# A change to a kernel

A Trainium2 kernel in raw Bass. Each change is traced through the code before it is run; then its result is given, and at the end why.

## The inputs

From the reference program:

~~~python
kernel_name = 'mk_gnn_ffn_d2_gnn_r32_0a91ad'
~~~

The reference program's inputs, by name, type and shape:

~~~text
x: float32 [3125, 256]
src: int32 [50000]
dst: int32 [50000]
edge_type_16: int32 [50000]
L0_gnn_W_self: float32 [3, 256, 256]
L0_gnn_W_neigh: float32 [3, 256, 256]
L0_gnn_bias: float32 [3, 256]
L0_ffn_gamma: float32 [256]
L0_ffn_beta: float32 [256]
L0_ffn_Wr: float32 [256, 8]
L0_ffn_br: float32 [8]
L0_ffn_W1: float32 [8, 256, 512]
L0_ffn_b1: float32 [8, 512]
L0_ffn_W2: float32 [8, 512, 256]
L0_ffn_b2: float32 [8, 256]
L1_gnn_relvectors: float32 [16, 256]
L1_gnn_w_ih: float32 [768, 256]
L1_gnn_w_hh: float32 [768, 256]
L1_gnn_b_ih: float32 [768]
L1_gnn_b_hh: float32 [768]
L1_ffn_gate_w: float32 [256, 16]
L1_ffn_gate_b: float32 [16]
L1_ffn_w1: float32 [16, 256, 512]
L1_ffn_b1: float32 [16, 512]
L1_ffn_w2: float32 [16, 512, 256]
L1_ffn_b2: float32 [16, 256]
L1_ffn_gamma: float32 [256]
L1_ffn_beta: float32 [256]
~~~

## The kernel

This version passes the check below. Parts that the changes do not touch are left out, as marked.

~~~python
from contextlib import ExitStack
import numpy as np
import concourse.bass as bass
from concourse import mybir
F32 = mybir.dt.float32
F16 = mybir.dt.float16
I32 = mybir.dt.int32
ALU = mybir.AluOpType
ACT = mybir.ActivationFunctionType
AX = mybir.AxisListType
P = 128
N_NODES = 3125
D = 256
KD = D // P
# ... lines 15 to 17 left out
NP = NT * P
LAST = N_NODES - (NT - 1) * P
REL_ROW = -(-LAST // 32) * 32
EROWS = 80
ECOLS = N_EDGES // EROWS
BLOCK = 125
KB = ECOLS // BLOCK
# ... lines 25 to 29 left out
BANKS = 3
# ... lines 31 to 39 left out
KH = HID // P
LAYERS = 3
# ... lines 42 to 49 left out
BANK = 512
# ... lines 51 to 72 left out
        def sem(name):
            self.held.append(self.nc.alloc_semaphore(tag + name))
            return self.held[-1]
        return sem
def at_start(k):
    return isinstance(k, int) and k == 0
def tile_loop(engine, step, n=2, ahead=0, behind=0):
    first = max(1, -(-behind // n))
    whole = (NT - ahead) // n
# ... lines 82 to 92 left out
def rows(t):
    return bass.ds(t * P, P)
def used_rows(t, whole=False):
# ... lines 96 to 104 left out
def build_counts(nc, ins, cst, dr):
    with ExitStack() as ctx:
        sb = lambda n, s, d=F32: ctx.enter_context(nc.sbuf_tensor(n, s, d))
        sem = cst.semaphores.stage("graph_")
        pb = lambda n: ctx.enter_context(nc.psum_tensor(n, [P, BANK], F32))
# ... lines 110 to 125 left out
        first = sb("first", [EROWS, KB])
# ... lines 127 to 142 left out
        ps = [pb(f"ps_counts{i}") for i in range(2 * BANKS)]
# ... lines 144 to 148 left out
        beyond_ready, counted, block_ready, begin_ready = (sem("beyond_ready"), sem("counted"), sem("block_ready"),
                                                           sem("begin_ready"))
# ... lines 151 to 172 left out
        with nc.Block() as block:
            @block.sync
            def _(sp):
# ... lines 176 to 186 left out
                sp.dma_start(dr.x0[N_NODES:NP, :], zeros[0:NP - N_NODES, :]).then_inc(filled, 16)
                sp.wait_ge(filled, 16 * 2)
            @block.gpsimd
            def _(pool):
# ... lines 191 to 230 left out
                nc.gpsimd.memset(cst.counts[:, :, STEPS * WSTEP * WIN:NP], 0.0).then_inc(padded, 1)
            @block.vector
            def _(dve):
# ... lines 234 to 398 left out
                dve.sem_inc(slow_finished, 1)
# ... lines 400 to 408 left out
            def _(pe):
                pe.sem_inc(bank_done, BANKS * 2)
# ... lines 411 to 478 left out
            def _(act):
                act.dma_start(raw[:, 2], ins["edge_type_16"].rearrange("(p e) -> p e", p=EROWS)).then_inc(edge_loaded, 16)
                nc.scalar.preload_act_table(ACT.Copy)
                act.sem_inc(moved, BANKS * 2)
                def step(it, b):
                    for a in range(BANKS):
                        act.wait_ge(bank_done, (it + 2) * BANKS + a + 1)
                        nc.scalar.copy(cst.counts[:, :, bass.ds((it * BANKS + a) * SUB * WIN, SUB * WIN)].rearrange("p s (j n) -> p s j n", j=SUB),
                                       ps[b * BANKS + a][:, 0:SUB * PLACES].rearrange("p (j s n) -> p s j n", j=SUB, n=WIN)).then_inc(moved, 1)
# ... lines 488 to 505 left out
def load_layer(sp, ins, cst, layer):
    for k in range(KD):
        sp.dma_start(cst.layer_weights[:, k, 0:D], ins["L0_gnn_W_self"][layer, rows(k), :]).then_inc(cst.layer_loaded, 16)
        sp.dma_start(cst.layer_weights[:, k, D:2 * D], ins["L0_gnn_W_neigh"][layer, rows(k), :]).then_inc(cst.layer_loaded, 16)
    sp.dma_start(cst.layer_bias, ins["L0_gnn_bias"][layer].partition_broadcast(P)).then_inc(cst.layer_loaded, 16)
def project(nc, ins, cst, dr, layer, source, parts, room, stages, earlier, source_stored):
    norm = layer == 0
    sem = cst.semaphores.stage(f"proj{layer}_")
    weights, bias, w_loaded = cst.layer_weights, cst.layer_bias, cst.layer_loaded
    w_count = 16 * LAYER_LOADS * (layer + 1)
    B = 4
# ... lines 517 to 521 left out
    stored = [sem(f"stored{b}") for b in range(2)]
# ... lines 523 to 530 left out
    def load(sp, t, b, use):
        if source_stored is not None:
            sp.wait_ge(source_stored[b % 2], use * 32 + (b // 2 + 1) * 16)
        sp.dma_start(h[b], source[rows(t), :]).then_inc(h_loaded[b], 16)
    def sync(sp):
        def step(k, b):
            t = k * B + b
            if not past(t + B):
                sp.wait_ge(normed if norm else turned, t + 1)
                if source_stored is not None:
                    sp.sem_inc(row_free, 1)
                load(sp, t + B, b, k + 1)
            sp.wait_ge(own_ready, t + 1)
            sp.dma_start(dr.own[rows(t), :], own[b % 2][:]).then_inc(stored[b % 2], 16)
# ... lines 545 to 597 left out
    def vector(dve):
# ... lines 599 to 604 left out
        def step(k, buf):
# ... lines 606 to 617 left out
            if not early(t - 2):
                dve.wait_ge(stored[b], (k * 2 + buf // 2) * 16)
            nc.vector.tensor_tensor(own[b][:], ps_o[b][:, 0:D], bias, ALU.add).then_inc(own_ready, 1)
        dve.wait_ge(w_loaded, w_count)
        if earlier is not None:
            dve.wait_ge(earlier.lo_ready, NT)
            for b in range(2):
                dve.wait_ge(earlier.stored[b], 16 * uses(b))
# ... lines 626 to 642 left out
    stages.own_ready, stages.lo_ready, stages.stored = own_ready, lo_ready, stored
    return stages
def aggregate(nc, ins, cst, dr, tag, parts, target, room, stages, mine, earlier, following=None, relu=False, residual=None,
              mixture=None, next_layer=None):
    sem = cst.semaphores.stage(tag)
    own, total, out, ps = room.own_in, room.total, room.out, room.ps
    loaded = [sem(f"loaded{b}") for b in range(2)]
    stored = [sem(f"stored{b}") for b in range(2)]
    summed, taken, ready = sem("summed"), sem("taken"), sem("ready")
    if mixture is not None:
        E, router, router_bias, gamma, beta, logit = mixture
        before, inner, xn, xT, stats = room.before, room.inner, room.xn, room.xT, room.stats
        weights, bias, scale, shift = room.router, room.bias, room.scale, room.shift
# ... lines 656 to 663 left out
    def sync(sp):
        def load(t, b):
            sp.dma_start(own[b], dr.own[rows(t), :]).then_inc(loaded[b], 16)
            if residual is not None:
                sp.dma_start(before[b], residual[rows(t), :]).then_inc(loaded[b], 16)
        def store_tokens(u, b):
            sp.wait_ge(normed, u + 1)
            sp.dma_start(dr.tokens[rows(u), :], xn[b][:]).then_inc(tokens_stored[b], 16)
        def step(k, b):
# ... lines 673 to 676 left out
            sp.dma_start(target[rows(t), :], out[b][:]).then_inc(stored[b], 16)
# ... lines 678 to 681 left out
        for b in range(2):
            sp.wait_ge(mine.stored[b], 16)
# ... lines 684 to 686 left out
        if mixture is not None:
            sp.dma_start(weights[:], router.rearrange("(k p) e -> p k e", p=P)).then_inc(w_loaded, 16)
            for to, row in ((bias[:], router_bias), (scale, gamma), (shift, beta)):
                sp.dma_start(to, row.partition_broadcast(P)).then_inc(w_loaded, 16)
        for b in range(2):
            sp.wait_ge(mine.stored[b], 16 * uses(b))
        loop(sp, step)
        if mixture is not None:
            store_tokens(NT - 1, (NT - 1) % 2)
            for b in range(2):
                sp.wait_ge(stored[b], 16 * uses(b))
# ... lines 698 to 754 left out
    def vector(dve):
        def token(u, b, stores):
# ... lines 757 to 765 left out
            nc.vector.tensor_tensor(xn[b][:], inner[b][:], shift, ALU.add).then_inc(normed, 1)
        def keep_logit(u, b):
            dve.wait_ge(scored, u + 1)
            nc.vector.tensor_tensor(tile_of(logit, u), ps_l[b][:, 0:E], bias[:], ALU.add).then_inc(logit_ready, 1)
        def step(k, b):
            t = k * 2 + b
            dve.wait_ge(summed, t + 1)
            if not at_start(k):
                dve.wait_ge(stored[b], k * 16)
# ... lines 775 to 801 left out
        if earlier is not None:
            for b in range(2):
                dve.wait_ge(earlier.stored[b], 16 * uses(b))
        if mixture is not None:
            for b in range(2):
                dve.wait_ge(mine.stored[b], 16 * uses(b))
            dve.sem_inc(logit_ready, 2)
# ... lines 809 to 814 left out
    stages.taken, stages.stored = taken, stored
    return stages
def run_layers(nc, ins, cst, dr, parts, mixture):
    sources, targets = (dr.x0, dr.h1, dr.h2), (dr.h1, dr.h2, dr.x1)
    with ExitStack() as ctx:
        sb = lambda n, s, d=F32: ctx.enter_context(nc.sbuf_tensor("layer_" + n, s, d))
# ... lines 821 to 824 left out
        room.own_in, room.total, room.out = [a[:] for a in pair("own_in", [P, D])], pair("total", [P, D]), pair("out", [P, D])
        room.hn = [a[:] for a in room.total]
        room.before, room.scale, room.shift = cst.layer_rows[0:2], cst.layer_rows[2], cst.layer_rows[3]
        room.inner, room.xn, room.xT = room.rest, room.own, room.hT
        E, odd = mixture[0], cst.layer_rows[4]
        room.stats = [[odd[:, (i * 2 + b) * 10:(i * 2 + b + 1) * 10] for b in range(2)] for i in range(2)]
        room.router, room.bias = odd[:, 40:40 + KD * E].rearrange("p (k e) -> p k e", k=KD), odd[:, 40 + KD * E:40 + (KD + 1) * E]
        room.ps_t, room.ps_n, room.ps_o = bank("ps_t", [P, KD, P]), bank("ps_n", [P, BANK]), bank("ps_o", [P, BANK])
        room.ps = bank("ps", [P, 2 * D])
        projects, sums = [Stages() for _ in range(LAYERS)], [Stages() for _ in range(LAYERS)]
        for layer in range(LAYERS):
            first, last = layer == 0, layer == LAYERS - 1
# ... lines 837 to 869 left out
def tile_ends(nc, engine, plan, experts):
    _, ends = nc.values_load_multi_w_load_instructions(plan.bounds[0:1, experts, 1:2].rearrange("p e c -> p (e c)"),
                                                       engines=[engine.engine], min_val=1, max_val=plan.most)
    return ends
def route(nc, cst, dr, tag, E, logit, plan, expert_weights):
    with ExitStack() as ctx:
        sb = lambda n, s, d=F32: ctx.enter_context(nc.sbuf_tensor(tag + n, s, d))
        sem = cst.semaphores.stage(tag)
        pb = lambda n, s: ctx.enter_context(nc.psum_tensor(tag + n, s, F32))
# ... lines 879 to 886 left out
        chosen = sb("chosen", [P, 2, NT, E])
# ... lines 888 to 892 left out
        ends = sb("ends", [P, E])
# ... lines 894 to 908 left out
        consts, numbered = sem("consts"), sem("numbered")
# ... lines 910 to 912 left out
        with nc.Block(no_gpsimd_drain=True) as block:
# ... lines 914 to 943 left out
            def _(dve):
                dve.wait_ge(consts, 1)
                wide = lambda a: a.unsqueeze(2).to_broadcast([P, NT, E])
                for c in range(2):
# ... lines 948 to 955 left out
                    nc.vector.tensor_tensor(chosen[:, c], key[:], wide(least[:]), ALU.is_equal)
                    dve.drain()
                    if c == 0:
                        nc.vector.scalar_tensor_tensor(logit[:], chosen[:, c], -3e38, logit[:], ALU.mult, ALU.add)
                        dve.drain()
                nc.vector.tensor_tensor(either[:], chosen[:, 0], chosen[:, 1], ALU.add).then_inc(picked, 1)
# ... lines 962 to 974 left out
                nc.vector.tensor_tensor_scan(ends[:], ones[:], tiles[:], 0.0, ALU.mult, ALU.add)
                dve.drain()
                nc.vector.tensor_copy(plan.bounds[:, :, 1], ends[0:1, :])
                nc.vector.tensor_tensor(base[:], ends[:], tiles[:], ALU.subtract)
                dve.drain()
                nc.vector.tensor_copy(plan.bounds[:, :, 0], base[0:1, :]).then_inc(bounds_ready, 1)
                nc.vector.tensor_tensor(upto[:].rearrange("p e t -> p (e t)"), upto[:].rearrange("p e t -> p (e t)"),
                                        ps_sum[:, 0:NT * E], ALU.subtract)
                dve.drain()
                nc.vector.scalar_tensor_tensor(upto[:], base[:].unsqueeze(2).to_broadcast([P, E, NT]), float(P), upto[:],
# ... lines 985 to 990 left out
                for c in range(2):
                    nc.vector.tensor_tensor(chosen[:, c], slot[:], chosen[:, c], ALU.mult)
                dve.drain()
                nc.vector.tensor_reduce(slot_f[:], chosen[:], AX.X, ALU.add)
# ... lines 995 to 1014 left out
                nc.vector.reciprocal(plan.weight[0][:], least[:])
                dve.drain()
                nc.vector.tensor_tensor(plan.weight[1][:], plan.weight[0][:], ratio[:], ALU.mult)
# ... lines 1018 to 1022 left out
                nc.vector.tensor_scalar(second, ps_token[1][:, 0:MT], 0.0, float(NP), ALU.not_equal, ALU.mult)
# ... lines 1024 to 1034 left out
            def _(pool):
# ... lines 1036 to 1043 left out
                iota(spare_row[:], [[0, 1]], 1, 2 * NP - HALF)
                iota(number[:], [[1, P], [0, NT]], 0).then_inc(numbered, 1)
                pool.wait_ge(token_ready, 1)
                for b in range(2):
                    pool.indirect_dma_start(expert_weights.fetched[:, b, :], None, dr.tokens, bass.IndirectOffsetOnAxis(
                        ap=plan.token[:, b:b + 1], axis=0)).then_inc(expert_weights.fetch_done[b], 16)
def open_experts(ctx, nc, cst, tag, experts, w1, w2, b1, buffers, shelf=()):
    weights = Weights()
    sb = lambda n, s: ctx.enter_context(nc.sbuf_tensor(tag + n, s, F32))
    sem = cst.semaphores.stage(tag)
    homes = list(shelf) + [sb(f"rows{b}", [P, KH * D])[:] for b in range(2 * buffers - len(shelf))]
    weights.up = [homes[2 * b].rearrange("p (k h) -> p k h", k=KD) for b in range(buffers)]
    weights.down = [homes[2 * b + 1].rearrange("p (k d) -> p k d", k=KH) for b in range(buffers)]
    weights.b1, weights.b1_rows, weights.b1_loaded = b1, sb("b1_rows", [experts * KH, P]), sem("b1_loaded")
    weights.fetched, weights.fetch_done = sb("fetched", [P, 2, D]), [sem(f"fetch_done{b}") for b in range(2)]
# ... lines 1059 to 1061 left out
def load_expert(sp, weights, e, b):
    sp.dma_start(weights.up[b], weights.w1[bass.ds(e, 1)].rearrange("a (k p) h -> p (a k) h", p=P)).then_inc(
        weights.loaded[b], 16)
    sp.dma_start(weights.down[b], weights.w2[bass.ds(e, 1)].rearrange("a (k p) d -> p (a k) d", p=P)).then_inc(
        weights.loaded[b], 16)
def run_experts(nc, cst, dr, tag, weights, b2, function, plan):
    with ExitStack() as ctx:
        sb = lambda n, s, d=F32: ctx.enter_context(nc.sbuf_tensor(tag + n, s, d))
        sem = cst.semaphores.stage(tag)
        pb = lambda n, s: ctx.enter_context(nc.psum_tensor(tag + n, s, F32))
        E, B = weights.experts, weights.buffers
        up, down, w_loaded = weights.up, weights.down, weights.loaded
        b1_rows, b1_loaded = weights.b1_rows, weights.b1_loaded
        b1_col = sb("b1_col", [P, E * KH])
# ... lines 1076 to 1082 stand in the diff
        y = sb("y", [P, 2, D])
        ps_x, ps_y, ps_b = pb("ps_x", [P, KD, P]), pb("ps_y", [P, BANK]), pb("ps_b", [P, BANK])
        ps_h = [pb(f"ps_h{c}", [P, BANK]) for c in range(KH)]
        b1_turned, b2_loaded = sem("b1_turned"), sem("b2_loaded")
        x_turned, xT_ready = sem("x_turned"), sem("xT_ready")
        h_ready, hT_ready, y_product, y_ready = sem("h_ready"), sem("hT_ready"), sem("y_product"), sem("y_ready")
        y_stored, y_free = sem("y_stored"), sem("y_free")
        row_ready, store_begun = sem("row_ready"), sem("store_begun")
        most = max_tiles(E)
        def expert_loop(step, ends):
            for e in range(E):
                step(e, e // B, e % B, ends[e - 1] if e > 0 else 0, ends[e])
        with nc.Block(no_gpsimd_drain=True) as block:
            @block.sync
            def _(sp):
                sp.dma_start(b2_all[:], b2.partition_broadcast(P)).then_inc(b2_loaded, 16)
                for e in range(E - B):
                    sp.wait_ge(y_ready, plan.ends_sp[e] + 1)
# ... lines 1101 to 1123 stand in the diff
                for b in range(2):
# ... lines 1125 to 1140 stand in the diff
                nc.tensor.transpose(ps_b[:, 0:E * KH], b1_rows[:], cst.ident[0:E * KH, 0:E * KH]).then_inc(b1_turned, 1)
                def turn(q):
                    pe.wait_ge(x_ready, q + 1)
# ... lines 1144 to 1147 left out
                def step(e, k, b, start, end):
                    with pe.Fori(start, end) as q:
# ... lines 1150 to 1157 left out
                        pe.wait_ge(y_ready, q + 1)
# ... lines 1159 to 1166 left out
            def _(act):
# ... lines 1168 to 1171 left out
                def step(e, k, b, start, end):
                    with act.Fori(start, end) as q:
                        for c in range(KH):
                            act.wait_ge(h_ready, q * KH + (c + 1))
                            nc.scalar.activation(hT[:, c, :], ps_h[c][:, 0:P], function,
                                                 bias=b1_col[:, bass.ds(e * KH + c, 1)]).then_inc(hT_ready, 1)
                        act.wait_ge(fetch_ready, q + 3)
                        act.wait_ge(x_turned, q + 2)
                        nc.scalar.copy(x[:], fetched[:, bass.ds(q % 2, 1), :].rearrange("p a d -> p (a d)")).then_inc(
                            x_ready, 1)
                expert_loop(step, plan.ends_act)
            @block.vector
            def _(dve):
                dve.sem_inc(y_ready, 1)
                nc.vector.tensor_copy(index[:], plan.token[:, 2:4]).then_inc(index_ready, 2)
                dve.wait_ge(fetch_ready, 1)
                nc.vector.tensor_copy(x[:], fetched[:, 0, :]).then_inc(x_ready, 1)
                dve.wait_ge(x_turned, 1)
                nc.vector.tensor_copy(xT[:], ps_x[:]).then_inc(xT_ready, 1)
                dve.wait_ge(fetch_ready, 2)
                nc.vector.tensor_copy(x[:], fetched[:, 1, :]).then_inc(x_ready, 1)
                dve.wait_ge(b2_loaded, 16)
                def step(e, k, b, start, end):
                    with dve.Fori(start, end) as q:
                        dve.wait_ge(x_turned, q + 2)
                        nc.vector.tensor_copy(xT[:], ps_x[:]).then_inc(xT_ready, 1)
                        dve.wait_ge(fetch_ready, q + 3)
                        nc.vector.tensor_copy(index[:, bass.ds(q % 2, 1)], plan.token[:, bass.ds(q + 4, 1)]).then_inc(index_ready, 1)
                        dve.wait_ge(y_product, q + 1)
                        dve.wait_ge(y_free, q + 1)
                        nc.vector.tensor_copy(row[:, bass.ds(q % 2, 1)], plan.row[:, bass.ds(q, 1)]).then_inc(row_ready, 1)
                        nc.vector.tensor_tensor(y[:, bass.ds(q % 2, 1), :].rearrange("p a d -> p (a d)"), ps_y[:, 0:D],
                                                b2_all[:, bass.ds(e, 1), :].rearrange("p a d -> p (a d)"),
                                                ALU.add).then_inc(y_ready, 1)
                end = 0
# ... lines 1207 to 1219 stand in the diff
    with ExitStack() as ctx:
        tag = "relate_"
        sb = lambda n, s, d=F32: ctx.enter_context(nc.sbuf_tensor(tag + n, s, d))
# ... lines 1223 to 1229 stand in the diff
        vectors = sb("vectors", [P, D])
        ps = [ctx.enter_context(nc.psum_tensor(tag + f"ps{b}", [P, 2 * D], F32)) for b in range(HEAD)]
        got = [sem(f"got{b}") for b in range(B)]
        stored, hn_stored, red_stored = ([sem(f"{n}{b}") for b in range(2)] for n in ("stored", "hn_stored", "red_stored"))
# ... lines 1234 to 1236 left out
        v_loaded, cleared, v_hi_ready, v_rest_ready, rels_ready = (sem("v_loaded"), sem("cleared"), sem("v_hi_ready"),
# ... lines 1238 to 1241 left out
        def sums_loop(engine, step):
            for t in range(HEAD + 2):
                step(t, t // 2, t % 2, t if t < HEAD else t % 2)
            with engine.Fori(HEAD // 2 + 1, NT // 2) as k:
                for b in range(2):
                    step(k * 2 + b, k, b, b)
            step(NT - 1, NT // 2, 0, 0)
        with nc.Block() as block:
            @block.sync
# ... lines 1251 to 1267 stand in the diff
                    sp.wait_ge(red_ready, t + 1)
# ... lines 1269 to 1275 stand in the diff
                sums_loop(sp, store_sums)
                for b in range(2):
                    sp.wait_ge(stored[b], 16 * uses(b))
                    sp.wait_ge(hn_stored[b], 16 * uses(b))
# ... lines 1280 to 1285 stand in the diff
                def source(s):
                    for d in range(HEAD):
                        last = nc.tensor.matmul(ps[d][:], cst.counts[:, bass.ds(s, 1), d * P:(d + 1) * P].rearrange("p a d -> p (a d)"),
                                                tile_of(parts, s), start=at_start(s), stop=isinstance(s, int) and s == NT - 1)
                        if isinstance(s, int) and s == NT - 1:
# ... lines 1291 to 1293 left out
                with pe.Fori(1, NT - 1) as s:
# ... lines 1295 to 1299 left out
                def step(t, k, b, bank):
                    if isinstance(t, int) and t < HEAD:
                        return
                    pe.wait_ge(red_ready, t - HEAD + 1 if isinstance(t, int) and t < HEAD + 2 else t - 1)
                    for s in range(NT):
                        last = nc.tensor.matmul(ps[bank][:], cst.counts[:, s, bass.ds(t * P, P)], parts[:, s, :],
# ... lines 1306 to 1309 left out
            def _(act):
# ... lines 1311 to 1334 left out
                act.wait_ge(v_loaded, 16)
                nc.scalar.copy(parts[rels, NT - 1, 0:D], vectors[rels, :]).then_inc(v_hi_ready, 1)
                act.wait_ge(v_rest_ready, 1)
                nc.scalar.activation(parts[rels, NT - 1, D:2 * D], rest[0][rels, :], ACT.Copy,
                                     scale=LO_SCALE).then_inc(rels_ready, 1)
            @block.vector
            def _(dve):
# ... lines 1342 to 1353 left out
                    nc.vector.tensor_tensor(rest[b][:], hn[b][:], tile_of(parts, u)[:, 0:D], ALU.subtract).then_inc(rest_ready, 1)
                def step(k, b):
                    t = k * B + b
# ... lines 1357 to 1371 stand in the diff
                        norm_of(t - 1, before_use, before_d)
                    dve.wait_ge(taken, t + 1)
# ... lines 1374 to 1388 left out
                dve.wait_ge(v_loaded, 16)
                nc.vector.tensor_tensor(rest[0][rels, :], vectors[rels, :], parts[rels, NT - 1, 0:D],
                                        ALU.subtract).then_inc(v_rest_ready, 1)
                def keep_sums(t, k, b, bank):
                    dve.wait_ge(summed, t + 1)
                    if early(t - 2):
                        dve.wait_ge(stored[b], 16 * uses(b))
                    else:
                        dve.wait_ge(red_stored[b], k * 16)
                    nc.vector.tensor_copy(mixed[b][:], ps[bank][:, 0:D])
                    dve.drain()
                    nc.vector.scalar_tensor_tensor(out[b][:], ps[bank][:, D:2 * D], 1.0 / LO_SCALE, mixed[b][:], ALU.mult,
# ... lines 1401 to 1403 left out
def combine(nc, cst, dr, tag, plan, tokens, base, gamma, output):
    with ExitStack() as ctx:
        sb = lambda n, s, d=F32: ctx.enter_context(nc.sbuf_tensor(tag + n, s, d))
# ... lines 1407 to 1413 stand in the diff
        ps = [ctx.enter_context(nc.psum_tensor(tag + f"ps{b}", [P, BANK], F32)) for b in range(B)]
        got = [sem(f"got{b}") for b in range(B)]
        stored = [sem(f"stored{b}") for b in range(2)]
        weights_ready, mixed, var_ready, std_ready = sem("weights_ready"), sem("mixed"), sem("var_ready"), sem("std_ready")
        inverted, centred, ready = sem("inverted"), sem("centred"), sem("ready")
        loop = lambda engine, step: tile_loop(engine, step, n=B, ahead=2, behind=B)
        buffer = lambda k, b: (k * 2 + b // 2, b % 2)
        with nc.Block() as block:
# ... lines 1422 to 1429 stand in the diff
                    if not past(t + B):
                        load(t + B, b)
                    if not early(t - 1):
                        store(t - 1, b - 1)
                def store(u, b):
                    sp.wait_ge(ready, u + 1)
                    if past(u + 1):
                        sp.dma_start(output[u * P:N_NODES, :], out[b % 2][0:LAST, :]).then_inc(stored[b % 2], 16)
                    else:
                        sp.dma_start(output[rows(u), :], out[b % 2][:]).then_inc(stored[b % 2], 16)
                for b in range(B):
                    load(b, b)
                    if b == 0:
                        sp.dma_start(scale[:], gamma.partition_broadcast(P)).then_inc(w_loaded, 16)
                tile_loop(sp, step, n=B, ahead=B, behind=2)
                store(NT - 1, NT - 1)
                for b in range(2):
                    sp.wait_ge(stored[b], 16 * uses(b))
            @block.tensor
# ... lines 1449 to 1460 stand in the diff
            def _(act):
                nc.scalar.preload_act_table(ACT.Sqrt)
                def spread_weights(t, b):
                    if not early(t - 2):
                        act.wait_ge(mixed, t - 1)
                    nc.scalar.activation(weigh[0][b][:], cst.ident[:], ACT.Copy, scale=plan.weight[0][:, bass.ds(t, 1)])
                    nc.scalar.activation(weigh[1][b][:], cst.ident[:], ACT.Copy,
                                         scale=plan.weight[1][:, bass.ds(t, 1)]).then_inc(weights_ready, 1)
# ... lines 1469 to 1478 left out
            def _(dve):
# ... lines 1480 to 1482 left out
                def norm_of(u, b):
                    nc.vector.scalar_tensor_tensor(normal[b % 2][:], ps[b][:, 0:D], small[b % 2][:, 6:7], scale[:], ALU.subtract,
                                                   ALU.mult).then_inc(centred, 1)
                def last_of(u, use, d):
                    dve.wait_ge(centred, u + 1)
                    dve.wait_ge(inverted, u + 1)
                    if not early(u - 2):
                        dve.wait_ge(stored[d], use * 16)
                    nc.vector.scalar_tensor_tensor(out[d][:], normal[d][:], small[d][:, 9:10], tile_of(base, u), ALU.mult,
                                                   ALU.add).then_inc(ready, 1)
                def step(k, b):
# ... lines 1494 to 1497 left out
                    dve.wait_ge(mixed, t + 1)
                    nc.vector.bn_stats(small[d][:, 0:6], ps[b][:, 0:D])
# ... lines 1500 to 1513 left out
def load_gru_rows(sp, ins, cst, w_rows):
    for i, n in enumerate(("L1_gnn_w_ih", "L1_gnn_w_hh")):
        sp.dma_start(w_rows[:, i], ins[n].rearrange("(g p) d -> p g d", p=P)).then_inc(cst.gru_rows_loaded, 16)
def gru(nc, ins, cst, dr, w_rows, sums, states, source, result, stats, E, router, router_bias, beta, tokens, logit):
    G = 3 * D
    GC = G // P
    with ExitStack() as ctx:
        sb = lambda n, s, d=F32: ctx.enter_context(nc.sbuf_tensor("gru_" + n, s, d))
        sem = cst.semaphores.stage("gru_")
        pb = lambda n, s: ctx.enter_context(nc.psum_tensor("gru_" + n, s, F32))
        B = 4
        wT = sb("wT", [P, 2, KD, G])
        bias = sb("bias", [P, 2, G])
        both = sb("both", [P, 2 * D])
        x = [[sb(f"x{b}_{i}", [P, D]) for i in range(2)] for b in range(B)]
        before = [sb(f"before{b}", [P, D]) for b in range(B)]
# ... lines 1530 to 1539 left out
        ps_t = [pb(f"ps_t{b}", [P, 2, KD, P]) for b in range(2)]
        ps_g = [pb(f"ps_g{b}", [P, 2 * D]) for b in range(2)]
        ps_n = [pb(f"ps_n{b}", [P, 2, D]) for b in range(2)]
        b_loaded, w_turned = sem("b_loaded"), sem("w_turned")
# ... lines 1544 to 1553 left out
        s_weights, s_bias, shift = sb("router", [P, KD, E]), sb("router_bias", [P, E]), sb("shift", [P, D])
        dev, inv = sb("dev", [P, NT]), sb("inv", [P, NT])
        scoreT = [sb(f"scoreT{b}", [P, KD, P]) for b in range(2)]
        ps_s, ps_l = pb("ps_s", [P, 2, KD, P]), pb("ps_l", [P, NT, E])
        turned_home = lambda u: ps_s[:, u % 2] if u < TAIL else ps_t[u % 2][:, 0]
        r_loaded, shift_loaded, kept, stored = sem("r_loaded"), sem("shift_loaded"), sem("kept"), sem("stored")
        measured, dev_ready, inv_ready = sem("measured"), sem("dev_ready"), sem("inv_ready")
        s_turned, sT_ready, scored = sem("s_turned"), sem("sT_ready"), sem("scored")
        parts_of = [slice(0, PART_A), slice(PART_A, PART_B), slice(PART_B, NT)]
# ... lines 1563 to 1570 stand in the diff
                        sp.wait_ge(used, t - (B - 1))
# ... lines 1572 to 1580 stand in the diff
                    sp.dma_start(dr.tokens[rows(u), :], tile_of(tokens, u)).then_inc(stored, 16)
                sp.wait_ge(stored, 16 * NT)
            @block.tensor
            def _(pe):
                pe.wait_ge(cst.gru_rows_loaded, 32)
                for n in range(2 * GC):
# ... lines 1587 to 1589 left out
                    for c in range(KD):
                        last = nc.tensor.transpose(w_banks[n % len(w_banks)][:, c * P:(c + 1) * P],
                                                   w_rows[:, i, g, c * P:(c + 1) * P], cst.ident[:])
# ... lines 1593 to 1601 left out
                def step(k, b):
# ... lines 1603 to 1606 left out
                    if not (at_start(k) and b < 2):
# ... lines 1608 to 1617 left out
                def turn_token(u, copied):
                    pe.wait_ge(kept, u + 1)
                    if copied > 0:
                        pe.wait_ge(sT_ready, copied)
                    for c in range(KD):
# ... lines 1623 to 1628 stand in the diff
                                                start=c == 0, stop=c == KD - 1, skip_group_check=True)
                    last.then_inc(scored, 1)
                def score_some(t):
                    for u in TURNED_AT.get(t - 1, ()):
                        score(u)
                    together = TURNED_AT.get(t, ())
# ... lines 1635 to 1641 stand in the diff
                        score_some(k * B + b)
                loop(pe, step_and_score)
                score_some(NT)
# ... lines 1645 to 1650 left out
            def _(act):
# ... lines 1652 to 1658 left out
                def deviation(i):
                    act.wait_ge(measured, i + 1)
                    nc.scalar.activation(dev[:, parts_of[i]], stats[:, parts_of[i], 1], ACT.Sqrt, bias=cst.eps[:]).then_inc(
# ... lines 1662 to 1667 left out
                def step(k, b):
                    t, d = k * B + b, b % 2
                    if not past(t + 1):
                        if not (at_start(k) and b == 0):
                            act.wait_ge(product, t)
                        copy_turned(t + 1, 1 - d)
                    if isinstance(t, int):
# ... lines 1675 to 1698 left out
            def _(dve):
# ... lines 1700 to 1702 left out
                dve.wait_ge(b_loaded, 32)
# ... lines 1704 to 1717 left out
                def step(k, b):
# ... lines 1719 to 1724 left out
                    dve.sem_inc(pre_ready, 1)
# ... lines 1726 to 1735 left out
                    if not isinstance(t, int):
                        return
                    for i, after in enumerate((PART_A, PART_B)):
                        if t == after:
                            dve.drain()
                            dve.sem_inc(measured, 1)
# ... lines 1742 to 1756 left out
                dve.sem_inc(measured, 1)
# ... lines 1758 to 1762 left out
                dve.wait_ge(r_loaded, 32)
                dve.wait_ge(scored, NT)
                nc.vector.tensor_tensor(logit[:], ps_l[:], s_bias[:].unsqueeze(1).to_broadcast([P, NT, E]), ALU.add)
            @block.gpsimd
            def _(pool):
                pool.wait_ge(shift_loaded, 16)
                for u in range(NT):
                    pool.wait_ge(kept, u + 1)
                    nc.gpsimd.tensor_tensor(tile_of(result, u), tile_of(result, u), shift[:], ALU.add)
def four_blocks(nc, ins, out):
    scratch = lambda n, r, c=D: nc.dram_tensor(n, [r, c], F32, kind="Internal").ap()
    dr = Scratch()
    dr.x0, dr.x1, dr.x2 = (scratch(f"x{i}", NP) for i in range(3))
    dr.h1, dr.h2 = scratch("h1", NP), scratch("h2", NP)
# ... lines 1777 to 1782 stand in the diff
        cst.semaphores = Semaphores(nc)
        cst.ident, cst.ones, cst.before = sb("ident", [P, P]), sb("ones", [P, P]), sb("before", [P, P])
        cst.eps = sb("eps", [P, 1])
        w_rows = sb("gru_rows", [P, 2, 3 * KD, D])
        with ExitStack() as graph:
            gb = lambda n, s, d=F32: graph.enter_context(nc.sbuf_tensor(n, s, d))
            cst.counts = gb("counts", [P, NT, NP], F16)
# ... lines 1790 to 1792 left out
            if True:
                cst.layer_weights = w_rows[:, 0, 0:2 * KD, :].rearrange("p (k c) d -> p k (c d)", k=KD)
                cst.layer_bias = w_rows[:, 0, 2 * KD, :]
                cst.layer_rows = [w_rows[:, 1, i, :] for i in range(3 * KD)]
# ... lines 1797 to 1799 left out
                with nc.sbuf_tensor("parts", [P, NT, 2 * D], F16) as parts:
                    run_layers(nc, ins, cst, dr, parts, (E0, ins["L0_ffn_Wr"], ins["L0_ffn_br"], ins["L0_ffn_gamma"],
                                                         ins["L0_ffn_beta"], logit0))
            def plan_for(stack, tag, experts):
                pb = lambda n, s, d=F32: stack.enter_context(nc.sbuf_tensor(tag + n, s, d))
                plan = Plan()
                plan.weight = [pb(f"weight{c}", [P, NT]) for c in range(2)]
                plan.bounds = pb("bounds", [1, experts, 2], I32)
                plan.most = max_tiles(experts)
                plan.token, plan.row = (pb(n, [P, max_tiles(experts) + 6], I32) for n in ("token", "row"))
                return plan
            with ExitStack() as mix:
                plan = plan_for(mix, "mix0_", E0)
                cst.semaphores.clear()
                with ExitStack() as matrices:
                    weights = open_experts(matrices, nc, cst, "experts0_", E0, ins["L0_ffn_W1"], ins["L0_ffn_W2"],
                                           ins["L0_ffn_b1"], 2, shelf=[
                                               w_rows[:].rearrange("p i c d -> p (i c d)")[:, i * KH * D:(i + 1) * KH * D]
# ... lines 1818 to 1821 left out
                with nc.sbuf_tensor("parts_rel", [P, NT, 2 * D], F16) as parts:
                    relate(nc, ins, cst, dr, plan, parts, w_rows)
        E1 = ins["L1_ffn_gate_w"].shape[1]
        x3, stats3 = sb("x3", [P, NT, D]), sb("x3_stats", [P, NT, 2])
        with ExitStack() as mix:
# ... lines 1827 to 1829 left out
            gru(nc, ins, cst, dr, w_rows, dr.red, dr.hn, dr.x2, x3, stats3, E1, ins["L1_ffn_gate_w"], ins["L1_ffn_gate_b"],
# ... lines 1831 to 1842 left out
    arrays, ins = {}, {}
# ... lines 1844 to 1846 left out
        ins[name] = nc.dram_tensor(f"in_{name}", a.shape, mybir.dt.from_np(a.dtype), kind="ExternalInput").ap()
# ... lines 1848 to 1851 left out
~~~

## The check

Each version is built for the chip and then run in the instruction-level simulator with its race detector on. The run must end, and the outputs must be finite and agree with the reference within bounds. A version can fail by a data race, a semaphore race, a deadlock, NaN or inf, wrong values, a read of memory that it has not written, or a refusal by the build. The simulator fills memory that was never written with NaN and refuses most reads of bytes that still belong to an earlier tile.

## Change 1, to the kernel above

~~~diff
--- before.py
+++ after.py
@@ -1076,7 +1076,7 @@
         b2_all = sb("b2_all", [P, E, D])
         fetched, fetch_done = weights.fetched, weights.fetch_done
         x, x_ready = sb("x", [P, D]), sem("x_ready")
-        index_ready, fetch_begun, fetch_ready = sem("index_ready"), sem("fetch_begun"), sem("fetch_ready")
+        index_ready, fetch_ready = sem("index_ready"), sem("fetch_ready")
         index, row = (sb(n, [P, 2], I32) for n in ("index", "row"))
         xT = sb("xT", [P, KD, P])
         hT = sb("hT", [P, KH, P])
@@ -1101,23 +1101,23 @@
                     load_expert(sp, weights, e + B, e % B)
             @block.gpsimd
             def _(pool):
-                total = pool.value_load(plan.bounds[0:1, E - 1, 1:2], min_val=1, max_val=most)
+                total = pool.value_load(plan.bounds[0:1, E - 1, 1:2], min_val=E, max_val=most)
                 pool.sem_inc(y_free, 2)
                 def fetch(k, b):
                     pool.wait_ge(fetch_done[b], k * 16 + 16)
                     pool.sem_inc(fetch_ready, 1)
                     pool.wait_ge(index_ready, k * 2 + (b + 1))
                     pool.wait_ge(x_ready, k * 2 + (b + 1))
-                    pool.sem_inc(fetch_begun, 1)
                     pool.indirect_dma_start(fetched[:, b, :], None, dr.tokens, bass.IndirectOffsetOnAxis(
                         ap=index[:, b:b + 1], axis=0)).then_inc(fetch_done[b], 16)
-                def store(k, b):
-                    first = isinstance(k, int) and k == 0 and b == 0
-                    if not first:
+                def store(k, b, free_one=True):
+                    if free_one:
                         pool.wait_ge(y_stored, k * 32 + b * 16)
                         pool.sem_inc(y_free, 1)
                     pool.wait_ge(row_ready, k * 2 + (b + 1))
                     pool.wait_ge(y_ready, k * 2 + (b + 2))
+                    store_one(b)
+                def store_one(b):
                     pool.sem_inc(store_begun, 1)
                     pool.indirect_dma_start(dr.chosen, bass.IndirectOffsetOnAxis(ap=row[:, b:b + 1], axis=0), y[:, b, :],
                                             None).then_inc(y_stored, 16)
@@ -1125,16 +1125,23 @@
                     fetch(0, b)
                 for b in range(2):
                     fetch(1, b)
-                    store(0, b)
-                pairs = nc.s_assert_within((total + 1) // 2 + 1, 3, most // 2 + 2,
-                                           skip_runtime_bounds_check_because="an expert has a tile")
-                with pool.Fori(2, pairs) as k:
+                    store(0, b, free_one=b > 0)
+                last = nc.s_assert_within((total - 1) // 2, (E - 1) // 2, most // 2,
+                                          skip_runtime_bounds_check_because="an expert has a tile")
+                with pool.Fori(2, last + 1) as k:
                     for b in range(2):
                         fetch(k, b)
                         store(k - 1, b)
-                pool.wait_ge(y_stored, pairs * 32 - 32)
                 for b in range(2):
-                    pool.wait_ge(fetch_done[b], pairs * 16 + 16)
+                    pool.wait_ge(fetch_done[b], last * 16 + 32)
+                    pool.sem_inc(fetch_ready, 1)
+                    if b == 0:
+                        pool.wait_ge(y_stored, last * 32)
+                        pool.sem_inc(y_free, 1)
+                    pool.wait_ge(row_ready, last * 2 + (b + 1))
+                    pool.wait_ge(y_ready, last * 2 + (b + 2))
+                    store_one(b)
+                pool.wait_ge(y_stored, last * 32 + 32)
             @block.tensor
             def _(pe):
                 pe.wait_ge(b1_loaded, 16)
@@ -1207,13 +1214,9 @@
                 for e in range(E):
                     begin, (end,) = end, tile_ends(nc, dve, plan, slice(e, e + 1))
                     step(e, e // B, e % B, begin, end)
-                total = dve.value_load(plan.bounds[0:1, E - 1, 1:2], min_val=1, max_val=most)
-                dve.wait_ge(store_begun, total + 0)
+                dve.drain()
                 dve.sem_inc(row_ready, 1)
                 dve.sem_inc(y_ready, 1)
-                dve.wait_ge(fetch_begun, total + 2)
-                dve.sem_inc(index_ready, 1)
-                dve.sem_inc(x_ready, 1)
 def relate(nc, ins, cst, dr, plan, parts, w_rows):
     rels = slice(REL_ROW, REL_ROW + N_REL)
     HEAD = 8
@@ -1223,7 +1226,7 @@
         pair = lambda n, s, d=F32: [sb(f"{n}{b}", s, d) for b in range(2)]
         sem = cst.semaphores.stage(tag)
         B = 4
-        y = [[w_rows[:, c, b, :] for c in range(2)] for b in range(B)]
+        y = [w_rows[:, 0:2, b, :] for b in range(B)]
         x = [w_rows[:, b // 2, B + b % 2, :] for b in range(B)]
         mixed, out, small = pair("mixed", [P, D]), pair("out", [P, D]), pair("small", [P, 10])
         hn, rest = pair("hn", [P, D]), pair("rest", [P, D])
@@ -1251,17 +1254,16 @@
             def _(sp):
                 def load(t, b):
                     sp.dma_start(x[b], dr.x1[rows(t), :]).then_inc(got[b], 16)
-                    for c in range(2):
-                        sp.dma_start(y[b][c], dr.chosen[bass.ds(c * NP + t * P, P), :]).then_inc(got[b], 16)
+                    sp.dma_start(y[b], dr.both_choices[rows(t)]).then_inc(got[b], 16)
                 def store_normed(u, b):
                     sp.wait_ge(normed, u + 1)
                     sp.dma_start(dr.hn[rows(u), :], hn[b % 2][:]).then_inc(hn_stored[b % 2], 16)
                 def step(k, b):
                     t = k * B + b
                     sp.wait_ge(taken, t + 1)
+                    sp.dma_start(dr.x2[rows(t), :], out[b % 2][:]).then_inc(stored[b % 2], 16)
                     if not past(t + B):
                         load(t + B, b)
-                    sp.dma_start(dr.x2[rows(t), :], out[b % 2][:]).then_inc(stored[b % 2], 16)
                     if not early(t - 1):
                         store_normed(t - 1, b + 1)
                 def store_sums(t, k, b, bank):
@@ -1269,7 +1271,6 @@
                     sp.dma_start(dr.red[rows(t), :], out[b][:]).then_inc(red_stored[b], 16)
                 for b in range(B):
                     load(b, b)
-                sp.dma_start(vectors[rels, :], ins["L1_gnn_relvectors"]).then_inc(v_loaded, 16)
                 tile_loop(sp, step, n=B, ahead=B, behind=2)
                 store_normed(NT - 1, NT - 1)
                 load_gru_rows(sp, ins, cst, w_rows)
@@ -1280,6 +1281,7 @@
                     sp.wait_ge(red_stored[b], 16 * uses(b))
             @block.gpsimd
             def _(pool):
+                pool.dma_start(vectors[rels, :], ins["L1_gnn_relvectors"]).then_inc(v_loaded, 16)
                 nc.gpsimd.memset(parts[REL_ROW:P, NT - 1, :], 0.0).then_inc(cleared, 1)
             @block.tensor
             def _(pe):
@@ -1357,15 +1359,15 @@
                     use, d = buffer(k, b)
                     behind = not early(t - 1)
                     before_use, before_d = buffer(k, b - 1) if b > 0 else buffer(k - 1, B - 1)
-                    dve.wait_ge(got[b], k * 48 + 48)
-                    nc.vector.scalar_tensor_tensor(mixed[d][:], y[b][0], plan.weight[0][:, bass.ds(t, 1)], x[b],
+                    dve.wait_ge(got[b], k * 32 + 32)
+                    nc.vector.scalar_tensor_tensor(mixed[d][:], y[b][:, 0, :], plan.weight[0][:, bass.ds(t, 1)], x[b],
                                                    ALU.mult, ALU.add).then_inc(begun, 1)
                     if behind:
                         inverse_of(t - 1, before_d)
                     if not early(t - 2):
                         dve.wait_ge(stored[d], use * 16)
                     dve.wait_ge(begun, t + 1)
-                    nc.vector.scalar_tensor_tensor(out[d][:], y[b][1], plan.weight[1][:, bass.ds(t, 1)], mixed[d][:],
+                    nc.vector.scalar_tensor_tensor(out[d][:], y[b][:, 1, :], plan.weight[1][:, bass.ds(t, 1)], mixed[d][:],
                                                    ALU.mult, ALU.add).then_inc(taken, 1)
                     if behind:
                         dve.wait_ge(inverted, t)
@@ -1407,7 +1409,7 @@
         pair = lambda n, s, d=F32: [sb(f"{n}{b}", s, d) for b in range(2)]
         sem = cst.semaphores.stage(tag)
         B = 4
-        y = [[sb(f"y{b}_{c}", [P, D]) for c in range(2)] for b in range(B)]
+        y = [sb(f"y{b}", [P, 2, D]) for b in range(B)]
         weigh = [pair(f"weigh{c}_", [P, P]) for c in range(2)]
         out, small, normal = pair("out", [P, D]), pair("small", [P, 10]), pair("normal", [P, D])
         scale, w_loaded = sb("gamma", [P, D]), sem("w_loaded")
@@ -1422,8 +1424,7 @@
             @block.sync
             def _(sp):
                 def load(t, b):
-                    for c in range(2):
-                        sp.dma_start(y[b][c][:], dr.chosen[bass.ds(c * NP + t * P, P), :]).then_inc(got[b], 16)
+                    sp.dma_start(y[b][:], dr.both_choices[rows(t)]).then_inc(got[b], 16)
                 def step(k, b):
                     t = k * B + b
                     sp.wait_ge(mixed, t + 1)
@@ -1449,12 +1450,12 @@
             def _(pe):
                 def step(k, b):
                     t = k * B + b
-                    pe.wait_ge(got[b], k * 32 + 32)
+                    pe.wait_ge(got[b], k * 16 + 16)
                     pe.wait_ge(weights_ready, t + 1)
                     if not early(t - B):
                         pe.wait_ge(centred, t - (B - 1))
                     for c in range(2):
-                        nc.tensor.matmul(ps[b][:, 0:D], weigh[c][b % 2][:], y[b][c][:], start=c == 0, stop=False)
+                        nc.tensor.matmul(ps[b][:, 0:D], weigh[c][b % 2][:], y[b][:, c, :], start=c == 0, stop=False)
                     nc.tensor.matmul(ps[b][:, 0:D], cst.ident[:], tile_of(tokens, t), start=False, stop=True).then_inc(mixed, 1)
                 loop(pe, step)
             @block.scalar
@@ -1563,8 +1564,10 @@
         with nc.Block() as block:
             @block.sync
             def _(sp):
-                for i, n in enumerate(("L1_gnn_b_ih", "L1_gnn_b_hh")):
-                    sp.dma_start(bias[:, i], ins[n].partition_broadcast(P)).then_inc(b_loaded, 16)
+                def load_router():
+                    sp.dma_start(s_weights[:], router.rearrange("(k p) e -> p k e", p=P)).then_inc(r_loaded, 16)
+                    sp.dma_start(s_bias[:], router_bias.partition_broadcast(P)).then_inc(r_loaded, 16)
+                    sp.dma_start(shift[:], beta.partition_broadcast(P)).then_inc(shift_loaded, 16)
                 def step(k, b):
                     t = k * B + b
                     if not at_start(k):
@@ -1572,9 +1575,11 @@
                     sp.dma_start(x[b][0][:], sums[rows(t), :]).then_inc(loaded[b], 16)
                     sp.dma_start(x[b][1][:], states[rows(t), :]).then_inc(loaded[b], 16)
                     sp.dma_start(before[b][:], source[rows(t), :]).then_inc(loaded[b], 16)
-                sp.dma_start(s_weights[:], router.rearrange("(k p) e -> p k e", p=P)).then_inc(r_loaded, 16)
-                sp.dma_start(s_bias[:], router_bias.partition_broadcast(P)).then_inc(r_loaded, 16)
-                sp.dma_start(shift[:], beta.partition_broadcast(P)).then_inc(shift_loaded, 16)
+                    if at_start(k) and b == 0:
+                        for i, n in enumerate(("L1_gnn_b_ih", "L1_gnn_b_hh")):
+                            sp.dma_start(bias[:, i], ins[n].partition_broadcast(P)).then_inc(b_loaded, 16)
+                    if at_start(k) and b == B - 1:
+                        load_router()
                 loop(sp, step)
                 for u in range(NT):
                     sp.wait_ge(kept, u + 1)
@@ -1623,6 +1628,8 @@
                         last = nc.tensor.transpose(turned_home(u)[:, c, :], tokens[:, u, c * P:(c + 1) * P], cst.ident[:])
                     last.then_inc(s_turned, 1)
                 def score(u):
+                    if u == 0:
+                        pe.wait_ge(r_loaded, 32)
                     pe.wait_ge(sT_ready, u + 1)
                     for c in range(KD):
                         last = nc.tensor.matmul(ps_l[:, u, :], scoreT[u % 2][:, c, :], s_weights[:, c, :],
@@ -1635,7 +1642,6 @@
                     for u in together:
                         turn_token(u, together[0])
                 turn(0, 1)
-                pe.wait_ge(r_loaded, 32)
                 def step_and_score(k, b):
                     step(k, b)
                     if isinstance(k, int):
@@ -1777,6 +1783,7 @@
     dr.own, dr.hn, dr.red = scratch("own", NP), scratch("hn", NP), scratch("red", NP)
     dr.packed = nc.dram_tensor("packed", [N_EDGES + 2 * P, 1], I32, kind="Internal").ap()
     dr.tokens, dr.chosen = scratch("tokens", NP), scratch("chosen", 2 * NP + P)
+    dr.both_choices = dr.chosen[0:2 * NP, :].rearrange("(c n) d -> n c d", c=2)
     with ExitStack() as ctx:
         sb = lambda n, s, d=F32: ctx.enter_context(nc.sbuf_tensor(n, s, d))
         cst = Resident()
~~~

### Trace

1. The diff, hunk by hunk.
 - `run_experts`: drops the semaphore `fetch_begun`. Pool's `total` bound becomes `min_val=E`. `store` is split into a guard and `store_one`. The loop bound becomes `last = (total - 1) // 2`, and a hand-written tail finishes the last pair (`fetched`, `row`, `y`, `y_stored`, `y_free`, `fetch_ready`). The DVE tail becomes a drain and two increments.
 - `relate`: `y[b]` becomes a `[P, 2, D]` view, loaded by one DMA from `dr.both_choices`. `got` goes from 48 to 32 a use. The store of `out` moves ahead of the next load, and the `vectors` load moves from SP to Pool.
 - `combine`: `y{b}` becomes `[P, 2, D]`, and `got` goes from 32 to 16.
 - `gru`: bias and router loads move into SP's first steps, and PE's `r_loaded` wait moves into `score(0)`.
 - `four_blocks`: adds `dr.both_choices`.

2. Trip counts in the expert stage, with q as tile number. 3200 node rows, padding included, with two choices give 6400 rows, so `total` is at least 50. For total = 50, last = 24; for an odd example, total = 49, last = 24 also. The prologue issues fetch(0), fetch(1) and stores 0 and 1. Loop trips k = 2..24 issue fetch(k) and store(k-1), so stores reach q = 47. The tail issues q = 48 and 49. That is 50 stores: every tile of the even case, and one extra in the odd case.

3. Does the last fetch complete and get counted? `route` fetched tiles 0 and 1, so `fetch_done[b]` starts at 16. Fetches k = 0..24 add 25*16, giving 416. The tail waits for `last * 16 + 32` = 416, which matches. `fetch_ready` is 50 after the fetches and 52 after the tail. DVE and ACT wait for `q + 3`, at most 52 for q = 49 and 51 for q = 48. Both are reached.

4. Are the removed DVE increments of `index_ready` and `x_ready` still needed? Fetch(24, 1) waits for 24*2+2 = 50 on each. DVE's 2 plus one a tile gives 51 for total = 49; `x_ready` gets 2 from DVE and one a tile from ACT, also 51. The old extra fetch is gone, so nothing waits above the supply.

5. Can the tail deadlock? At b = 0 the increment makes `fetch_ready` 51, which releases DVE's q = 48. That tile also needs `y_free` 49: 2 initially plus one from each of stores 1..47 is 49. The tail's wait for `y_stored` 768 covers stores 0..47, then `y_free` becomes 50, which q = 49 needs. Pool's `row_ready` 49 and `y_ready` 50 come from q = 48. At b = 1 it waits for 50 and 51. In the even case q = 49 supplies them; in the odd case the DVE's final increments do. Every link has a producer already able to run.

6. Can the new increments meet a wait early? `dve.drain()` precedes `dve.sem_inc(row_ready, 1)`. The Trainium skill's PSUM page says a drain waits for the engine to go fully idle, so the preceding tile's attached increments have fired. PE's and SP's `y_ready` waits therefore see ordered values. The removed `store_begun` wait held the extra increment back, but no `>=` wait needs that.

7. What does the odd extra store send? `row[:, 1]` and `y[:, 1]` still hold q = 47. It writes the same bytes to the same rows as store 47, and `pool.wait_ge(y_stored, last * 32)` at b = 0 proved store 47 complete. No engine writes those two slots any more.

8. Are stores 48 and 49 ordered? Formerly each store waited for all its predecessors. The tail's b = 1 has no `y_stored` wait, so both scatters into `dr.chosen` can be in flight; the Trainium skill's DMA page says the same queue does not order two DMAs. They read different `y` and `row` slots. Their destinations are one row per token choice, plus spare rows for padding. Tiles 48 and 49 both hold padding only if the last expert has a single tile in the even case; the odd pair is 48 and 47 with the same condition. With experts of several tiles the earlier tile is full and the destinations are disjoint. The row construction is partly left out, and whether the detector treats a scatter as covering the entire tensor is not shown. This remains a possible data race, unproved. The final `y_stored` wait of 32*25 = 800 covers all 50.

9. Bounds: `last` is at most (most-1)//2, inside `most // 2`, and at least (E-1)//2. A real last of about 24 makes the loop run. Register waits of this form existed before.

10. `both_choices` maps `[n, c, d]` to row c*NP + n. For t = 3, c = 1 it gives NP + 384 + p, the same rows as the old `c * NP + t * P`. The partition dimension is outermost on both sides and the last dimension is contiguous. In `relate`, `w_rows[:, 0:2, b, :]` is exactly the former two slices, disjoint from `x` at columns 4 and 5.

11. `relate` counts: each use adds 16 for x and 16 for y. Use k waits for `k * 32 + 32`, and a reload happens only after `taken`, so uses never mix. The moved `out` store still follows `taken`; DVE's `stored[d]` wait guards reuse. On Pool, the `vectors` DMA precedes a memset of other bytes; both readers, ACT and DVE, wait for `v_loaded` 16, and a Pool DMA posts the full 16.

12. `combine`: one DMA a use, `k * 16 + 16`, and the reload follows `mixed`, which the last matmul of that tile raises. The rhs `y[b][:, c, :]` is `[128, 256]` fp32, with 256 output columns in one bank. Size per partition is unchanged: 2*D a buffer.

13. `gru`: k = 0 is a Python integer, since `tile_loop` uses `first = max(1, ...)`, so both loads are issued once. DVE waits for `b_loaded` 32; Pool waits for `shift_loaded`; DVE and PE wait for `r_loaded` 32. PE's `score(0)` must come before other scores. `sT_ready, u + 1` and `TURNED_AT` suggest increasing u, though the table is left out. SP reaches the router load before any `used` wait, so PE cannot starve it.

14. Weighing: every semaphore count closes for even and odd totals, and the views name the same bytes. The riskiest new access is the final unguarded `store_one(1)` beside `store_one(0)`. Separate `y` slots and the `last * 32` wait close the SBUF side and the repeated rows, leaving only a conservative detector or a one-tile last expert. The forecast is a pass, with a data race as the main alternative.

Verdict before the run: it passes the check (chance of passing: 69 in 100).

### Result

The version failed with a data race.

~~~text
RaceCondition: Single-core race (core 0)
WRITE(chosen) without proper synchronization with prior op WRITE(chosen) that updates experts1_y_stored to 976, but this WRITE only waited on experts1_y_stored >= 960 since its last clear or decrement (55 increments before that are not counted). Both are SDMA packets (numbered per (queue, engine) ring, over the whole run, in the order their producers registered them): prior is packet #245 on SWDGE queue 0 (qPoolDynamic) engine 15; current is packet #246 on SWDGE queue 0 (qPoolDynamic) engine 15: same ring (engine 15), but no packet from #245 up to (not including) #246 carries DMB or WB, and a  [cut]
Prior Instruction I-11189 :  PL DMACopy out=[dt.float32@chosen_set:[[256, 6528], [1, 256]]] in=[dt.float32@experts1_y_set:[[512, 128], [1, 256]], dt.int32@experts1_row_set:[[2, 128], [1, 1]], R[Pool_last_index_11187]] queue=qPoolDynamic mode=Copy oob_is_err=True cce_op=AluOpType.bypass single_packet=False ant_dge_precooked=False  update:S[experts1_y_stored]+=16
Current Instruction I-11199 :  PL DMACopy out=[dt.float32@chosen_set:[[256, 6528], [1, 256]]] in=[dt.float32@experts1_y_set+256:[[512, 128], [1, 256]], dt.int32@experts1_row_set+1:[[2, 128], [1, 1]], R[Pool_last_index_11197]] queue=qPoolDynamic mode=Copy oob_is_err=True cce_op=AluOpType.bypass single_packet=False ant_dge_precooked=False  update:S[experts1_y_stored]+=16
~~~

## Trying a fix

Step 8 found this. With experts1 `last` = 30, the tail waits for `experts1_y_stored` >= 960; `store_one(0)` (I-11189) raises it to 976 and `store_one(1)` (I-11199) scatters into `chosen` without waiting for that. The message is cut after "and a".

~~~diff
--- before.py
+++ after.py
@@ -1136,6 +1136,6 @@
                     pool.wait_ge(fetch_done[b], last * 16 + 32)
                     pool.sem_inc(fetch_ready, 1)
+                    pool.wait_ge(y_stored, last * 32 + b * 16)
                     if b == 0:
-                        pool.wait_ge(y_stored, last * 32)
                         pool.sem_inc(y_free, 1)
                     pool.wait_ge(row_ready, last * 2 + (b + 1))
~~~

At b = 1 Pool now waits for 976, which the store at b = 0 supplies by itself, so the second scatter follows the first. The final wait stays at 992, and `y_free` keeps its count. No deadlock arises, since that store's waits precede its issue. The run had already reached the second expert stage; what remains unseen is mainly `combine`, with its new view and its 16 a use, whose counts close. Chance of passing: 91 in 100.

The patched version ran through, but was refused by a rule of the check.

~~~text
negative_wait: it waits on a semaphore against a negative constant, or a register that may be negative, for which a chip waits for ever: leave such a wait out: ['Pool_tmp_11173', 'Pool_tmp_11177', 'Pool_tmp_11183', 'Pool_tmp_11186', 'Pool_tmp_11195', 'Pool_tmp_11199', 'Pool_tmp_11206', 'Pool_tmp_6135', 'Pool_tmp_6139', 'Pool_tmp_6145', 'Pool_tmp_6148', 'Pool
~~~

### A second try, on top of the first

The first fault is gone: the patched version ran through. The refusal exposes another, which the race had hidden. It names Pool registers used by waits; the list is cut in the middle of a name. The change computes `last` from `(total - 1) // 2`, and the tail waits on multiples of it such as `last * 32`. The check evidently takes no lower bound of 1 from the load or the assertion, so a zero `total` makes `last` negative. The old `pairs * 32 - 32` came from `(total + 1) // 2 + 1` and stays at zero or above. A repair needs waits free of a subtraction. `total // 2` gives the same `last` for an odd total. An even total gets one more pair, repeating two finished stores, so DVE must supply `row_ready` and `y_ready` with two increments each.

~~~diff
--- before.py
+++ after.py
@@ -1127,5 +1127,5 @@
                     fetch(1, b)
                     store(0, b, free_one=b > 0)
-                last = nc.s_assert_within((total - 1) // 2, (E - 1) // 2, most // 2,
+                last = nc.s_assert_within(total // 2, E // 2, most // 2,
                                           skip_runtime_bounds_check_because="an expert has a tile")
                 with pool.Fori(2, last + 1) as k:
@@ -1216,6 +1216,6 @@
                     step(e, e // B, e % B, begin, end)
                 dve.drain()
-                dve.sem_inc(row_ready, 1)
-                dve.sem_inc(y_ready, 1)
+                dve.sem_inc(row_ready, 2)
+                dve.sem_inc(y_ready, 2)
 def relate(nc, ins, cst, dr, plan, parts, w_rows):
     rels = slice(REL_ROW, REL_ROW + N_REL)
~~~

For total = 50, `last` = 25: `index_ready` and `x_ready` reach the needed 52, `fetch_done` 432, `row_ready` 52, `y_ready` 53 and `y_stored` 832. Both repeated stores wait for their predecessors and send unchanged slots to the same rows. For total = 49 one increment of each pair is spare. No wait then subtracts from a loaded value. The main risk is that the rule objects to something other than that subtraction. Chance of passing: 79 in 100.

The patched version passed the check.

The patched version passed but was not run on a chip. The wait for `last * 32 + b * 16` cures the race and gives up the overlap of the last two stores. For an even `total`, `total // 2` also adds two fetches and two repeated stores, so the exact tail is partly lost: against the kernel before the change, an even `total` now has the same number of fetches and two stores more. The real `total` is positive, so that second edit meets the check's rule, not a fault that a chip would meet here. The try's sentence that a repair needs waits free of a subtraction was too strict: the kernel before the change passed with `pairs * 32 - 32`. A count whose result cannot be negative would do.

## Why change 1 failed

Two DMA writes that may touch the same bytes of `chosen` need a wait on the first one's full completion; the Trainium skill's DMA page says that a shared queue or engine does not replace it. Before the change every store but the first passed through `pool.wait_ge(y_stored, k * 32 + b * 16)`. The tail kept that wait for b = 0 alone.

The second rule is the check's own: no wait may use a register that it takes as possibly negative. `total - 1` was followed by a halving and multiplications, and the check passed once that subtraction was gone, with the assertion still in place. This fits a check that does not rely on the stated bounds.

On a chip harm from the race is unlikely (not run): token rows must be distinct, `both_choices` reads only `0:2 * NP`, and in the odd case the repeated store follows the completion of the store it repeats. Spare-row writes then do not matter. The row construction is partly left out.

The trace in hindsight. Step 8 found the exact pair, "Stores 48 and 49" in its numbering, and cited the right rule, but left the race "unproved". The target rows are data, and the old `store` waited for all predecessors. The loss of that protection at b = 1 was the evidence. Step 14 named the risk again and still forecast a pass, although separate `y` slots and the `last * 32` wait do not order the b = 1 write after the b = 0 write.

The report names the `experts1_` stage. The same lines serve `experts0_`, and the runs do not show why the race was not reported there; whether shared spare rows or the detector's view of the scatter decided it stays open.

Step 2's total of 50 sits at the lower bound, and step 9 took "about 24" for the real last; the message implies last = 30 in that stage, hence a total of 61 or 62. Step 9 also found the bounds of `last` in order and passed over what the check makes of `total - 1` in a wait. The true value is positive, but the first patched version was refused for it. Its sentence that register waits of this form existed before does not hold for these counts: the old ones in this Pool code came from `total + 1` or from loop counters, none from `total - 1`.

To carry over. When a loop's last trips are peeled by hand, check that each DMA write that may touch the bytes of an earlier one keeps its wait on the earlier one's full completion, an indirect scatter whose rows are not known to be distinct included, and that no new wait count rests on a subtraction whose result the check may take as negative.
